# A change to a kernel

A Trainium2 kernel in Tile for eight cores. Each change is traced through the code before it is run; then its result is given, and at the end why.

## The inputs

From the reference program:

~~~python
kernel_name = 'mk_decoder_preln_d1_seqx_r4_095a4c'
~~~

The reference program's inputs, by name, type and shape, before any split over the cores:

~~~text
x: bfloat16 [4, 1024, 256]
ctx_1024: bfloat16 [4, 77, 256]
L0_attn_qkv_w: bfloat16 [768, 256]
L0_attn_qkv_b: bfloat16 [768]
L0_attn_out_w: bfloat16 [256, 256]
L0_attn_out_b: bfloat16 [256]
L0_xattn_Wq: bfloat16 [256, 256]
L0_xattn_bq: bfloat16 [256]
L0_xattn_Wk: bfloat16 [256, 256]
L0_xattn_bk: bfloat16 [256]
L0_xattn_Wv: bfloat16 [256, 256]
L0_xattn_bv: bfloat16 [256]
L0_xattn_Wo: bfloat16 [256, 256]
L0_xattn_bo: bfloat16 [256]
L0_ffn_W_router: bfloat16 [256, 8]
L0_ffn_b_router: bfloat16 [8]
L0_ffn_W1: bfloat16 [8, 256, 1024]
L0_ffn_b1: bfloat16 [8, 1024]
L0_ffn_W2: bfloat16 [8, 1024, 256]
L0_ffn_b2: bfloat16 [8, 256]
~~~

## The kernel

This version passes the check below. Lines that stand in the diff are not repeated here, as marked.

~~~python
import ml_dtypes
import numpy as np
import concourse.bass as bass
from concourse import mybir
from concourse.kernels.custom_comms.mesh import tile_mesh_allgather_device
from contextlib import ExitStack
BF = mybir.dt.bfloat16
F32 = mybir.dt.float32
AF = mybir.ActivationFunctionType
OP = mybir.AluOpType
AX = mybir.AxisListType
D, H, DH = 256, 16, 16
S, SQ, CTX = 1024, 512, 77
NE, FF = 8, 1024
I32 = mybir.dt.int32
PSUM = bass.MemoryType.PSUM
CHUNKS = ((0, 256), (256, 256))
def input_shard_spec():
    return {
        "x": (("core_a", "core_b"), None, None),
        "ctx_1024": (("core_a", "core_b"), None, None),
    }
def _tables():
    il = np.arange(128)
    q = np.zeros((128, SQ))
    kown = np.zeros((128, SQ))
    koth = np.zeros((2, 128, SQ))
    for j in range(4):
        for qb in range(4):
            sl = slice(128 * qb, 128 * qb + 128)
            q[32 * j + 16 + qb, sl] = 1
            q[32 * j + 20 + qb, sl] = 1
            q[32 * j + 24 + qb, sl] = il
            for lb in range(4):
                kl = slice(128 * lb, 128 * lb + 128)
                for tab, dist in ((kown, lb - qb), (koth[0], lb + 4 - qb), (koth[1], lb - 4 - qb)):
                    s = np.sign(dist)
                    tab[32 * j + 16 + qb, kl] = -4 * 128 * abs(dist)
                    tab[32 * j + 20 + qb, kl] = -4 * s * il
                    tab[32 * j + 24 + qb, kl] = 4 * s
        kown[32 * j + 28 : 32 * j + 30] = 1
        koth[:, 32 * j + 28 : 32 * j + 30] = 1
    slope = np.zeros((128, 4))
    for t in range(4):
        for j in range(4):
            slope[32 * j + 16 : 32 * j + 28, t] = 0.5 ** (4 * t + j)
            slope[32 * j + 28 : 32 * j + 32, t] = 1
    dist = np.abs(il[:, None] - il[None, :]).astype(np.float32)
    selb = np.zeros((128, 128))
    for j in range(4):
        selb[32 * j + 16, 32 * j : 32 * j + 32] = 1
    return q, kown, koth, slope, dist, selb
def kernel(tc, ins, outs):
    nc = tc.nc
    ins = {k: v[:] for k, v in ins.items()}
    out = outs[0][:].rearrange("b s d -> (b s) d")
    bf = lambda a: np.ascontiguousarray(a).astype(ml_dtypes.bfloat16)
    tq, tko, tkx, tslope, tdist, tselb = _tables()
    c_id = nc.inline_tensor(bf(np.eye(128)), name="c_id")
    c_q = nc.inline_tensor(bf(tq), name="c_q")
# ... lines 61 to 67 stand in the diff
    def sync(a, b):
        tc.add_manual_dep(a.ins, b.ins.name, mybir.DependencyInfo(mybir.DependencyClass.Sync, mybir.DependencyReason.DATA), reason="order")
    with ExitStack() as es:
        cst = es.enter_context(tc.tile_pool(name="cst", bufs=1))
        wk = es.enter_context(tc.tile_pool(name="wk", bufs=2))
        pp = es.enter_context(tc.tile_pool(name="pp", bufs=8))
        ps2 = es.enter_context(tc.tile_pool(name="ps2", bufs=3, space=PSUM))
        ps1 = es.enter_context(tc.tile_pool(name="ps1", bufs=1, space=PSUM))
        def C(shape, dt, name):
            return cst.tile(shape, dt, name=name)
        def big(shape, dt, name):
# ... lines 79 to 111 stand in the diff
        vaug = C([128, 8, H, 32], BF, "vaug")
        nc.gpsimd.memset(wqT[:, :, :, 16:32], 0.0)
# ... lines 114 to 151 stand in the diff
                nc.tensor.transpose(p[:, 128 * i : 128 * i + 128], wqkv[:, i, 128 * c : 128 * c + 128], ident[:])
            pv = p[:].rearrange("p (h w e) -> p h w e", h=H, w=3)
# ... lines 154 to 232 stand in the diff
            for c in range(2):
                nc.gpsimd.tensor_copy(wop[:, c, :, :, 0:16], woutr[:, c, :].rearrange("p (t j e) -> p t j e", t=4, j=4))
            for t in range(4):
                p = pt([128, 256], BF, "wT2")
# ... lines 237 to 252 stand in the diff
            wvec = C([128, 2], F32, "wvec")
            for lw, rw, dst in ((xw["Wk"], xw["Wq"], mT), (xw["Wv"], xWoT, nT)):
                p = pt([128, 2, D], F32, "mp")
                for a in range(2):
# ... lines 257 to 262 stand in the diff
                    nc.tensor.matmul(p[:, a : a + 1], xw["Wk"][:, c, 128 * a : 128 * a + 128], bqc(c), start=c == 0, stop=c == 1)
            for a in range(2):
                for c in range(2):
# ... lines 266 to 290 stand in the diff
            if chain[0] is not None:
                nosync(insts[0], chain[0])
            chain[0] = insts[-1]
        def attention(q0, Q, hooks):
            nk = 512 // Q
            nb = 8 // nk
            batches = [(t, b) for t in range(4) for b in range(nb)]
            live = {}
            accs = {}
            def scores(n):
                t, b = batches[n]
                sps = [big([128, 2, nk, Q], F32, "sp") for _ in range(2)]
                mm = []
                for kk in range(nk):
                    kb = b * nk + kk
                    for j in range(4):
                        r = 32 * j
                        mm.append(nc.tensor.matmul(sps[j // 2][:, j % 2, kk, :], kT[r : r + 32, t, kb // 4, 128 * (kb % 4) : 128 * (kb % 4) + 128], qT[r : r + 32, t, q0 : q0 + Q], start=True, stop=True, skip_group_check=True))
                pe_block(mm)
                live[n] = sps
            def exps(n):
                t, b = batches[n]
                out = []
                for pr, sp in enumerate(live[n]):
                    pe = pp.tile([128, 2, nk, Q], BF, name="pe")
                    a = nc.scalar.activation(pe[:], sp[:], AF.Exp, scale=0.25)
                    for kk in range(nk):
                        kb = b * nk + kk
                        o = 128 * kb - q0
                        if 0 <= o < Q:
                            h0 = 4 * t + 2 * pr
                            nc.gpsimd.tensor_tensor(pe[:, :, kk, o : o + 128], pe[:, :, kk, o : o + 128], ex[:, h0 : h0 + 2, :], OP.mult)
                    out.append(pe)
                live[n] = out
                return a
            def pv(n):
                t, b = batches[n]
                if b == 0:
                    accs[t] = ps1.tile([128, Q], F32, name="acc", tag="acc")
                acc = accs[t]
                pes = live.pop(n)
                mm = []
                for kk in range(nk):
                    kb = b * nk + kk
                    for j in range(4):
                        mm.append(nc.tensor.matmul(acc[32 * j : 32 * j + 32, :], vaug[:, kb, 4 * t + j, :], pes[j // 2][:, j % 2, kk, :], start=kb == 0, stop=kb == 7, skip_group_check=True))
                pe_block(mm)
                if b == nb - 1:
                    finish(t)
            def finish(t):
                acc = accs.pop(t)
                oraw = wk.tile([128, Q], BF, name="oraw")
                nc.vector.tensor_copy(oraw[:], acc[:])
                lb = pt([128, Q], F32, "lb")
                nc.tensor.matmul(lb[:], selb[:], oraw[:], start=True, stop=True)
                rl = wk.tile([128, Q], F32, name="rl")
                nc.vector.tensor_scalar(rl[:], lb[:], 1e-30, 0.0, OP.subtract, OP.max)
                nc.vector.reciprocal(rl[:], rl[:])
                nc.vector.tensor_tensor(attT[:, t, q0 : q0 + Q], oraw[:], rl[:], OP.mult)
            scores(0)
            for n in range(len(batches)):
                if n + 1 < len(batches):
                    scores(n + 1)
                a = exps(n)
                if n >= 1:
                    pv(n - 1)
                for f in hooks.get(n, ()):
                    f(a)
            pv(len(batches) - 1)
# ... lines 360 to 379 stand in the diff
                nm = wk.tile([128, 1], F32, name="nm")
                nc.vector.tensor_reduce(nm[:], p[:], AX.X, OP.max)
                nc.vector.tensor_scalar(nm[:], nm[:], -1.0 / 16, None, OP.mult)
                px = wk.tile([128, CTX], BF, name="px")
                ls = wk.tile([128, 1], F32, name="ls")
# ... lines 385 to 404 stand in the diff
                nc.vector.tensor_tensor(lg[:], p[:], brb[:], OP.add)
                m8 = wk.tile([128, 8], F32, name="m8")
                nc.vector.max(m8[:], lg[:])
                nm = wk.tile([128, 1], F32, name="nm2")
                nc.vector.tensor_scalar(nm[:], m8[:, 0:1], -1.0, None, OP.mult)
                ee = wk.tile([128, NE], F32, name="ee")
                nc.scalar.activation(ee[:], lg[:], AF.Exp, bias=nm[:])
                s2 = wk.tile([128, 1], F32, name="s2")
                nc.vector.scalar_tensor_tensor(wm[:, tt, :], lg[:], m8[:, 1:2], ee[:], OP.is_ge, OP.mult, accum_out=s2[:])
# ... lines 414 to 446 stand in the diff
            every = C([128, 8, nt * D], BF, "every%d" % k)
            nc.vector.tensor_copy(mine[:], res[:, q0 // 128 : q0 // 128 + nt, :].rearrange("p t d -> p (t d)"))
            tile_mesh_allgather_device(tc, every[:], mine[:], "R p f -> S p R f", replica_groups=[list(range(8))])
            o = out.rearrange("(r t p) d -> p r t d", r=8, p=128)
            for r in range(8):
# ... lines 452 to 473 stand in the diff
~~~

## The check

Each version is built for the chip and then run in the instruction-level simulator with its race detector on. The run must end, and the outputs must be finite and agree with the reference within bounds. A version can fail by a data race, a semaphore race, a deadlock, NaN or inf, wrong values, a read of memory that it has not written, or a refusal by the build. The simulator fills memory that was never written with NaN and refuses most reads of bytes that still belong to an earlier tile. Tile gives a tile its slot at its first write; tiles of one tag take their slots in the order in which the code first writes them, while other ready work may be reordered; a deadlock over slots is found when the kernel is built. The race detector takes semaphore waits and drains, with what follows from them, as order. Queue order serves between TensorE's matmuls and transposes, except in the row-tile case below; on another engine it does not order a compute instruction's write after an earlier compute instruction's read, whatever the distance. It also counts as data races, when nothing orders them, two engines on one PSUM bank and 32-partition quadrant, reads included; two matmuls from different row tiles of one tiling mode into one bank and quadrant; and two Pool instructions in which different Q7 cores both read or both write the same 16 partitions, the cores being counted from each operand's start partition. A wait on an engine's compute instruction covers its earlier compute instructions. Most reads of SBUF or PSUM bytes last written under another tensor's name are refused, padding included.

## Change 1, to the kernel above

~~~diff
--- before.py
+++ after.py
@@ -61,7 +61,6 @@
     c_ko = nc.inline_tensor(bf(tko), name="c_ko")
     c_kx = nc.inline_tensor(bf(tkx), name="c_kx")
     c_sl = nc.inline_tensor(tslope.astype(np.float32), name="c_sl")
-    c_dist = nc.inline_tensor(tdist, name="c_dist")
     c_selb = nc.inline_tensor(bf(tselb), name="c_selb")
     def nosync(a, b):
         tc.add_manual_dep(a.ins, b.ins.name, mybir.DependencyInfo(mybir.DependencyClass.NoSync, mybir.DependencyReason.DATA), reason="order")
@@ -79,33 +78,40 @@
             return ps2.tile(shape, dt, name=name, tag="sp")
         def pt(shape, dt, name):
             return ps1.tile(shape, dt, name=name, tag="ps1")
+        def order(insts):
+            for a, b in zip(insts, insts[1:]):
+                nosync(b, a)
+        xt = C([128, 8, D], BF, "xt")
+        wqkv = C([128, 6, D], BF, "wqkv")
+        ident = C([128, 128], BF, "ident")
+        qtab = C([128, SQ], BF, "qtab")
+        ktab = C([128, 2, SQ], BF, "ktab")
+        slope = C([128, 4], F32, "slope")
+        x = ins["x"]
         half = nc.sync.snap(nc.sync.partition_id() % 2)
-        xt = C([128, 8, D], BF, "xt")
-        x = ins["x"]
-        nc.sync.dma_start(xt[:, 0:4, :], x[0, bass.ds(half * 512, 512), :].rearrange("(t p) d -> p t d", p=128))
-        wqkv = C([128, 6, D], BF, "wqkv")
-        nc.scalar.dma_start(wqkv[:], ins["L0_attn_qkv_w"].rearrange("(i p) d -> p i d", p=128))
-        nc.sync.dma_start(xt[:, 4:8, :], x[0, bass.ds((1 - half) * 512, 512), :].rearrange("(t p) d -> p t d", p=128))
-        ident = C([128, 128], BF, "ident")
-        nc.scalar.dma_start(ident[:], c_id[:])
+        order([
+            nc.sync.dma_start(xt[:, 0:4, :], x[0, bass.ds(half * 512, 512), :].rearrange("(t p) d -> p t d", p=128)),
+            nc.sync.dma_start(xt[:, 4:8, :], x[0, bass.ds((1 - half) * 512, 512), :].rearrange("(t p) d -> p t d", p=128)),
+            nc.sync.dma_start(ktab[:, 1, :], c_kx[bass.ds(half, 1)].rearrange("o p s -> p (o s)")),
+        ])
+        order([
+            nc.scalar.dma_start(ident[:], c_id[:]),
+            nc.scalar.dma_start(wqkv[:], ins["L0_attn_qkv_w"].rearrange("(i p) d -> p i d", p=128)),
+            nc.scalar.dma_start(qtab[:], c_q[:]),
+            nc.scalar.dma_start(ktab[:, 0, :], c_ko[:]),
+        ])
+        rq = C([128, 128], BF, "rq")
+        nc.vector.memset(rq[0:32, :], 0.0)
+        qb = ins["L0_attn_qkv_b"].rearrange("(t j w e) -> t j w e", t=4, j=4, w=3)
+        disti = C([128, 128], I32, "disti")
         dist = C([128, 128], F32, "dist")
-        nc.gpsimd.dma_start(dist[:], c_dist[:])
-        qtab = C([128, SQ], BF, "qtab")
-        nc.scalar.dma_start(qtab[:], c_q[:])
-        ktab = C([128, 2, SQ], BF, "ktab")
-        nc.scalar.dma_start(ktab[:, 0, :], c_ko[:])
-        nc.sync.dma_start(ktab[:, 1, :], c_kx[bass.ds(half, 1)].rearrange("o p s -> p (o s)"))
-        slope = C([128, 4], F32, "slope")
-        nc.gpsimd.dma_start(slope[:], c_sl[:])
-        rows = C([128, 128], BF, "rows")
-        nc.vector.memset(rows[:], 0.0)
-        qb = ins["L0_attn_qkv_b"].rearrange("(t j w e) -> t j w e", t=4, j=4, w=3)
-        nc.gpsimd.dma_start(rows[70:74, :].rearrange("t (j e) -> t j e", j=4)[:, :, 0:16], qb[:, :, 0, :])
-        nc.gpsimd.dma_start(rows[0:64, :], ins["L0_ffn_b1"].rearrange("e (c f) -> (e c) f", f=128))
-        for i, n in enumerate(("L0_xattn_bq", "L0_xattn_bk", "L0_xattn_bv")):
-            nc.gpsimd.dma_start(rows[64 + 2 * i : 66 + 2 * i, :], ins[n].rearrange("(c f) -> c f", f=128))
-        bvb = C([128, H, DH], BF, "bvb")
-        nc.sync.dma_start(bvb[:], ins["L0_attn_qkv_b"].rearrange("(h w e) -> h w e", h=H, w=3)[:, 2, :].partition_broadcast(128))
+        order([
+            nc.gpsimd.iota(disti[:], [[1, 128]], base=0, channel_multiplier=-1),
+            nc.gpsimd.dma_start(rq[0:4, :].rearrange("t (j e) -> t j e", j=4)[:, :, 0:16], qb[:, :, 0, :]),
+            nc.gpsimd.dma_start(slope[:], c_sl[:]),
+            nc.gpsimd.dma_start(rq[4:8, :].rearrange("t (j e) -> t j e", j=4)[:, :, 0:16], qb[:, :, 2, :]),
+        ])
+        nc.vector.scalar_tensor_tensor(dist[:], disti[:], -1.0, disti[:], OP.mult, OP.max)
         wqT = C([128, 2, H, 32], BF, "wqT")
         wkT = C([128, 2, H, 32], BF, "wkT")
         wvT = C([128, 2, H, DH], BF, "wvT")
@@ -114,38 +120,39 @@
         nc.gpsimd.memset(wkT[:, :, :, 16:32], 0.0)
         nc.gpsimd.memset(vaug[:, :, :, 16:32], 1.0)
         def rsqrt(mv, n, tag):
-            v = wk.tile([128, n], F32, name=tag + "v", tag="rs_v")
-            y = wk.tile([128, n], F32, name=tag + "y", tag="rs_y")
-            a = wk.tile([128, n], F32, name=tag + "a", tag="rs_a")
-            u = wk.tile([128, n], F32, name=tag + "u", tag="rs_u")
+            v = wk.tile([128, n], F32, name=tag + "v", tag="rs_v", bufs=4)
+            y = wk.tile([128, n], F32, name=tag + "y", tag="rs_y", bufs=4)
+            a = wk.tile([128, n], F32, name=tag + "a", tag="rs_a", bufs=4)
+            u = wk.tile([128, n], F32, name=tag + "u", tag="rs_u", bufs=4)
             nc.vector.tensor_scalar(v[:], mv[:, :, 1], 1e-5, None, OP.add)
-            nc.vector.tensor_scalar(y[:].bitcast(I32), v[:].bitcast(I32), 1, None, OP.logical_shift_right)
-            nc.vector.tensor_scalar(y[:].bitcast(I32), y[:].bitcast(I32), -1.0, 1597463007.0, OP.mult, OP.add)
+            nc.vector.tensor_scalar(y[:].bitcast(I32), v[:].bitcast(I32), -0.5, 1597463007.0, OP.mult, OP.add)
             nc.vector.tensor_scalar(a[:], v[:], -0.5, None, OP.mult)
             for _ in range(3):
                 nc.vector.tensor_tensor(u[:], y[:], y[:], OP.mult)
                 nc.vector.tensor_tensor(u[:], u[:], a[:], OP.mult)
                 nc.vector.scalar_tensor_tensor(y[:], u[:], 1.5, y[:], OP.add, OP.mult)
             return y
-        def layernorm(src, n, dstT, name, xn=None):
-            st = wk.tile([128, n, 6], F32, name=name + "_st", tag="ln_st")
-            mv = wk.tile([128, n, 2], F32, name=name + "_mv", tag="ln_mv")
+        def layernorm(src, n, dstT, name, neng=None, eveng=None, ps=None):
+            st = wk.tile([128, n, 6], F32, name=name + "_st", tag="ln_st", bufs=4)
+            mv = wk.tile([128, n, 2], F32, name=name + "_mv", tag="ln_mv", bufs=4)
             for i in range(n):
                 nc.vector.bn_stats(st[:, i, :], src(i))
+            for i in range(n):
                 nc.vector.bn_aggr(mv[:, i, :], st[:, i, :])
             rs = rsqrt(mv, n, name)
-            if xn is None:
-                xn = wk.tile([128, n, D], BF, name=name + "_xn", tag="ln_xn")
-            p = big([128, 2, n * 128], BF, name + "_T")
+            xn = wk.tile([128, n, D], BF, name=name + "_xn", tag="ln_xn", bufs=4)
+            p = (ps or big)([128, 2, n * 128], BF, name + "_T")
             for i in range(n):
-                nc.vector.tensor_scalar(xn[:, i, :], src(i), mv[:, i, 0:1], rs[:, i : i + 1], OP.subtract, OP.mult)
+                (neng or nc.vector).tensor_scalar(xn[:, i, :], src(i), mv[:, i, 0:1], rs[:, i : i + 1], OP.subtract, OP.mult)
                 for c in range(2):
                     nc.tensor.transpose(p[:, c, 128 * i : 128 * i + 128], xn[:, i, 128 * c : 128 * c + 128], ident[:])
-            nc.vector.tensor_copy(dstT, p[:])
+            (eveng or nc.vector.tensor_copy)(dstT, p[:])
             return xn
         ex = C([128, H, 128], BF, "ex")
-        for h in range(H):
-            nc.scalar.activation(ex[:, h, :], dist[:], AF.Exp, scale=-(0.5**h))
+        def ex_heads(t):
+            for h in range(4 * t, 4 * t + 4):
+                nc.scalar.activation(ex[:, h, :], dist[:], AF.Exp, scale=-(0.5**h))
+        ex_heads(0)
         for c in range(2):
             p = big([128, 6 * 128], BF, "wT")
             for i in range(6):
@@ -154,79 +161,95 @@
             nc.scalar.copy(wqT[:, c, :, 0:16], pv[:, :, 0, :])
             nc.scalar.copy(wkT[:, c, :, 0:16], pv[:, :, 1, :])
             nc.scalar.copy(wvT[:, c], pv[:, :, 2, :])
-        cols = C([128, 128], F32, "cols")
-        colsb = C([128, 128], BF, "colsb")
-        p = big([128, 128], BF, "rowsT")
-        nc.tensor.transpose(p[:], rows[:], ident[:])
-        nc.scalar.copy(cols[:], p[:])
-        nc.scalar.copy(colsb[:], p[:])
-        b1c = lambda e, f: cols[:, e * 8 + f : e * 8 + f + 1]
-        bqc = lambda c: colsb[:, 64 + c : 65 + c]
-        bkc = lambda c: colsb[:, 66 + c : 67 + c]
-        bvc = lambda c: colsb[:, 68 + c : 69 + c]
-        qbc = lambda t: cols[:, 70 + t : 71 + t]
+        qcol = C([128, 4], F32, "qcol")
+        vcolb = C([128, 4], BF, "vcolb")
+        p = pt([128, 32], BF, "rqT")
+        nc.tensor.transpose(p[:], rq[0:32, :], ident[0:32, 0:32])
+        nc.scalar.copy(qcol[:], p[:, 0:4])
+        nc.scalar.copy(vcolb[:], p[:, 4:8])
         qT = C([128, 4, SQ], BF, "qT")
         kT = C([128, 4, 2, 512], BF, "kT")
         xnT = C([128, 2, S], BF, "xnT")
-        def prep_q(t):
-            p = big([128, 512], F32, "qp")
-            for c in range(2):
-                nc.tensor.matmul(p[:], wqT[:, c, 4 * t : 4 * t + 4, :].rearrange("p h e -> p (h e)"), xnT[:, c, 0:512], start=c == 0, stop=c == 1)
-            nc.vector.scalar_tensor_tensor(qT[:, t, :], p[:], qbc(t), qtab[:], OP.add, OP.add)
-        def prep_k(t, hf):
-            p = big([128, 512], F32, "kp")
-            for c in range(2):
-                nc.tensor.matmul(p[:], wkT[:, c, 4 * t : 4 * t + 4, :].rearrange("p h e -> p (h e)"), xnT[:, c, 512 * hf : 512 * hf + 512], start=c == 0, stop=c == 1)
-            nc.vector.scalar_tensor_tensor(kT[:, t, hf, :], ktab[:, hf, :], slope[:, t : t + 1], p[:], OP.mult, OP.add)
-        def prep_v(kb):
-            p = big([128, 2, 256], F32, "vp")
+        def prep_q(t, lo=0, n=512, ps=None):
+            p = (ps or pt)([128, n], F32, "qp")
+            for c in range(2):
+                nc.tensor.matmul(p[:], wqT[:, c, 4 * t : 4 * t + 4, :].rearrange("p h e -> p (h e)"), xnT[:, c, lo : lo + n], start=c == 0, stop=c == 1)
+            nc.vector.scalar_tensor_tensor(qT[:, t, lo : lo + n], p[:], qcol[:, t : t + 1], qtab[:, lo : lo + n], OP.add, OP.add)
+        def prep_k(t, hf, lo=0, n=512, ps=None):
+            p = (ps or pt)([128, n], F32, "kp")
+            for c in range(2):
+                nc.tensor.matmul(p[:], wkT[:, c, 4 * t : 4 * t + 4, :].rearrange("p h e -> p (h e)"), xnT[:, c, 512 * hf + lo : 512 * hf + lo + n], start=c == 0, stop=c == 1)
+            nc.vector.scalar_tensor_tensor(kT[:, t, hf, lo : lo + n], ktab[:, hf, lo : lo + n], slope[:, t : t + 1], p[:], OP.mult, OP.add)
+        def prep_v(kb, ps=None):
+            p = (ps or pt)([128, 2, 256], F32, "vp")
             for i in range(2):
                 for c in range(2):
                     nc.tensor.matmul(p[:, i, :], xnT[:, c, 128 * (kb + i) : 128 * (kb + i) + 128], wvT[:, c].rearrange("p h e -> p (h e)"), start=c == 0, stop=c == 1)
-            for i in range(2):
-                nc.vector.tensor_tensor(vaug[:, kb + i, :, 0:16], p[:, i, :].rearrange("p (h e) -> p h e", h=H), bvb[:], OP.add)
-        layernorm(lambda i: xt[:, i, :], 4, xnT[:, :, 0:512], "ln1a")
-        prep_q(0)
-        prep_k(0, 0)
-        layernorm(lambda i: xt[:, 4 + i, :], 4, xnT[:, :, 512:1024], "ln1b")
-        prep_k(0, 1)
+            nc.vector.tensor_copy(vaug[:, kb : kb + 2, :, 0:16], p[:].rearrange("p i (h e) -> p i h e", h=H))
+        layernorm(lambda i: xt[:, i, :], 2, xnT[:, :, 0:256], "ln1a")
+        prep_q(0, 0, 256, big)
+        prep_k(0, 0, 0, 256, big)
+        layernorm(lambda i: xt[:, 2 + i, :], 2, xnT[:, :, 256:512], "ln1b")
+        prep_k(0, 0, 256, 256)
         prep_v(0)
-        def bcast(src, name, n=128, eng=nc.gpsimd):
-            t = C([n, src.shape[-1]], BF, name)
-            eng.dma_start(t[:], src.partition_broadcast(n))
-            return t
+        layernorm(lambda i: xt[:, 4 + i, :], 2, xnT[:, :, 512:768], "ln1c", neng=nc.gpsimd, ps=pt)
+        layernorm(lambda i: xt[:, 6 + i, :], 2, xnT[:, :, 768:1024], "ln1d", neng=nc.gpsimd, ps=pt)
+        rows = C([128, 128], BF, "rows")
+        nc.vector.memset(rows[:], 0.0)
         selb = C([128, 128], BF, "selb")
-        nc.gpsimd.dma_start(selb[:], c_selb[:])
-        outbb = bcast(ins["L0_attn_out_b"], "outbb")
-        brb = bcast(ins["L0_ffn_b_router"], "brb")
-        bo1 = bcast(ins["L0_xattn_bo"], "bo1", n=1)
+        outb1 = C([1, D], BF, "outb1")
+        brb = C([128, NE], BF, "brb")
+        bo1 = C([1, D], BF, "bo1")
         woutr = C([128, 2, D], BF, "woutr")
-        nc.gpsimd.dma_start(woutr[:], ins["L0_attn_out_w"].rearrange("(c p) d -> p c d", p=128))
-        xw = {}
-        for n in ("Wq", "Wk", "Wv", "Wo"):
-            xw[n] = C([128, 2, D], BF, "x" + n)
-            nc.gpsimd.dma_start(xw[n][:], ins["L0_xattn_" + n].rearrange("(c p) d -> p c d", p=128))
+        xw = {n: C([128, 2, D], BF, "x" + n) for n in ("Wq", "Wk", "Wv", "Wo")}
         ctxr = C([CTX, D], BF, "ctxr")
-        nc.gpsimd.dma_start(ctxr[:], ins["ctx_1024"][0])
         wrt = C([128, 2, NE], BF, "wrt")
-        nc.gpsimd.dma_start(wrt[:], ins["L0_ffn_W_router"].rearrange("(c p) e -> p c e", p=128))
         b2t = C([NE, D], BF, "b2t")
-        nc.gpsimd.dma_start(b2t[:], ins["L0_ffn_b2"])
         ones1 = C([1, 128], BF, "ones1")
         nc.gpsimd.memset(ones1[:], 1.0)
         w1 = C([128, NE, 2, FF], BF, "w1")
         w2 = C([128, NE, 8, D], BF, "w2")
-        def load_experts(after):
+        def late_loads(after):
+            ld = [
+                (selb[:], c_selb[:]),
+                (woutr[:], ins["L0_attn_out_w"].rearrange("(c p) d -> p c d", p=128)),
+                (xw["Wo"][:], ins["L0_xattn_Wo"].rearrange("(c p) d -> p c d", p=128)),
+                (ctxr[:], ins["ctx_1024"][0]),
+                (xw["Wk"][:], ins["L0_xattn_Wk"].rearrange("(c p) d -> p c d", p=128)),
+                (xw["Wq"][:], ins["L0_xattn_Wq"].rearrange("(c p) d -> p c d", p=128)),
+                (xw["Wv"][:], ins["L0_xattn_Wv"].rearrange("(c p) d -> p c d", p=128)),
+                (rows[0:64, :], ins["L0_ffn_b1"].rearrange("e (c f) -> (e c) f", f=128)),
+            ]
+            ld += [(rows[64 + 2 * i : 66 + 2 * i, :], ins["L0_xattn_" + n].rearrange("(c f) -> c f", f=128)) for i, n in enumerate(("bq", "bk", "bv"))]
+            ld += [
+                (outb1[:], ins["L0_attn_out_b"].partition_broadcast(1)),
+                (bo1[:], ins["L0_xattn_bo"].partition_broadcast(1)),
+                (brb[:], ins["L0_ffn_b_router"].partition_broadcast(128)),
+                (wrt[:], ins["L0_ffn_W_router"].rearrange("(c p) e -> p c e", p=128)),
+                (b2t[:], ins["L0_ffn_b2"]),
+            ]
             for e in range(NE):
-                a = nc.sync.dma_start(w1[:, e], ins["L0_ffn_W1"][e].rearrange("(c p) f -> p c f", p=128))
-                nc.sync.dma_start(w2[:, e], ins["L0_ffn_W2"][e].rearrange("(c p) d -> p c d", p=128))
-                if e == 0:
-                    sync(a, after)
+                ld.append((w1[:, e], ins["L0_ffn_W1"][e].rearrange("(c p) f -> p c f", p=128)))
+                ld.append((w2[:, e], ins["L0_ffn_W2"][e].rearrange("(c p) d -> p c d", p=128)))
+            prev = None
+            for d, s in ld:
+                a = nc.sync.dma_start(d, s)
+                sync(a, after)
+                if prev is not None:
+                    nosync(a, prev)
+                prev = a
         woT = C([128, 4, 2, 128], BF, "woT")
         xWoT = C([128, 2, D], BF, "xWoT")
         gT = C([128, 2, CTX], BF, "gT")
         kbr = C([1, CTX], BF, "kbr")
         vo = C([CTX, D], BF, "vo")
+        outr = C([1, D], BF, "outr")
+        cols = C([128, 72], F32, "cols")
+        colsb = C([128, 72], BF, "colsb")
+        b1c = lambda e, f: cols[:, e * 8 + f : e * 8 + f + 1]
+        bqc = lambda c: colsb[:, 64 + c : 65 + c]
+        bkc = lambda c: colsb[:, 66 + c : 67 + c]
+        bvc = lambda c: colsb[:, 68 + c : 69 + c]
         def late_weights():
             wop = C([128, 2, 4, 4, 32], BF, "wop")
             nc.gpsimd.memset(wop[:], 0.0)
@@ -237,16 +260,29 @@
                 for i in range(2):
                     nc.tensor.transpose(p[:, 128 * i : 128 * i + 128], wop[:, i, t].rearrange("p j e -> p (j e)"), ident[:])
                 nc.vector.tensor_copy(woT[:, t].rearrange("p c o -> p (c o)"), p[:])
+                yield
+            p = pt([1, D], F32, "obp")
+            for t in range(4):
+                nc.tensor.matmul(p[:], vcolb[:, t : t + 1], woT[:, t].rearrange("p c o -> p (c o)"), start=t == 0, stop=t == 3)
+            nc.vector.tensor_tensor(outr[:], p[:], outb1[:], OP.add)
+            yield
+            p = pt([128, 128], BF, "rowsT")
+            nc.tensor.transpose(p[:], rows[:], ident[:])
+            nc.vector.tensor_copy(cols[:], p[:, 0:72])
+            nc.vector.tensor_copy(colsb[:], p[:, 0:72])
+            yield
             p = pt([128, 2, 256], BF, "wT2")
             for c in range(2):
                 for i in range(2):
                     nc.tensor.transpose(p[:, c, 128 * i : 128 * i + 128], xw["Wo"][:, i, 128 * c : 128 * c + 128], ident[:])
             nc.vector.tensor_copy(xWoT[:], p[:])
+            yield
             ctxT = C([128, 2, CTX], BF, "ctxT")
             p = pt([128, 2, CTX + 1], BF, "ctxp")
             for c in range(2):
                 nc.tensor.transpose(p[:, c, 0:CTX], ctxr[:, 128 * c : 128 * c + 128], ident[0:CTX, 0:CTX])
             nc.vector.tensor_copy(ctxT[:], p[:, :, 0:CTX])
+            yield
             mT = C([128, 2, D], BF, "mT")
             nT = C([128, 2, D], BF, "nT")
             uvec = C([128, 2], BF, "uvec")
@@ -257,6 +293,7 @@
                     for c in range(2):
                         nc.tensor.matmul(p[:, a, :], lw[:, c, 128 * a : 128 * a + 128], rw[:, c, :], start=c == 0, stop=c == 1)
                 nc.vector.tensor_copy(dst[:], p[:])
+                yield
             p = pt([128, 4], F32, "up")
             for a in range(2):
                 for c in range(2):
@@ -266,25 +303,31 @@
                     nc.tensor.matmul(p[:, 2 + a : 3 + a], xw["Wq"][:, c, 128 * a : 128 * a + 128], bkc(c), start=c == 0, stop=c == 1)
             nc.vector.tensor_copy(uvec[:], p[:, 0:2])
             nc.vector.tensor_copy(wvec[:], p[:, 2:4])
+            yield
+            p = pt([128, 2, CTX], F32, "gp")
             for a in range(2):
-                p = pt([128, CTX], F32, "gp")
-                for c in range(2):
-                    nc.tensor.matmul(p[:], mT[:, c, 128 * a : 128 * a + 128], ctxT[:, c, :], start=c == 0, stop=c == 1)
-                nc.vector.tensor_scalar(gT[:, a, :], p[:], wvec[:, a : a + 1], None, OP.add)
+                for c in range(2):
+                    nc.tensor.matmul(p[:, a, :], mT[:, c, 128 * a : 128 * a + 128], ctxT[:, c, :], start=c == 0, stop=c == 1)
+            for a in range(2):
+                nc.vector.tensor_scalar(gT[:, a, :], p[:, a, :], wvec[:, a : a + 1], None, OP.add)
+            yield
             p = pt([1, CTX], F32, "kbp")
             for c in range(2):
                 nc.tensor.matmul(p[:], uvec[:, c : c + 1], ctxT[:, c, :], start=c == 0, stop=c == 1)
             nc.vector.tensor_copy(kbr[:], p[:])
+            yield
             c2 = C([1, D], BF, "c2")
             p = pt([1, D], F32, "c2p")
             for c in range(2):
                 nc.tensor.matmul(p[:], bvc(c), xWoT[:, c, :], start=c == 0, stop=c == 1)
             nc.vector.tensor_tensor(c2[:], p[:], bo1[:], OP.add)
+            yield
             p = pt([CTX, D], F32, "vop")
             for c in range(2):
                 nc.tensor.matmul(p[:], ctxT[:, c, :], nT[:, c, :], start=c == 0, stop=False)
             nc.tensor.matmul(p[:], ones1[:, 0:CTX], c2[:], start=False, stop=True)
             nc.vector.tensor_copy(vo[:], p[:])
+            yield
         attT = C([128, 4, SQ], BF, "attT")
         chain = [None]
         def pe_block(insts):
@@ -360,20 +403,22 @@
         res = C([128, 4, D], F32, "res")
         wm = C([128, 4, NE], F32, "wm")
         xn3T = C([128, 2, SQ], BF, "xn3T")
-        def middle(q0, Q):
+        def middle(q0, Q, ps):
             tts = range(q0 // 128, (q0 + Q) // 128)
             nt = len(tts)
             for tt in tts:
-                p = pt([128, 256], F32, "op")
+                p = ps([128, 256], F32, "op")
                 for t in range(4):
-                    nc.tensor.matmul(p[:], attT[:, t, 128 * tt : 128 * tt + 128], woT[:, t].rearrange("p c o -> p (c o)"), start=t == 0, stop=t == 3)
+                    nc.tensor.matmul(p[:], attT[:, t, 128 * tt : 128 * tt + 128], woT[:, t].rearrange("p c o -> p (c o)"), start=t == 0, stop=False)
+                nc.tensor.matmul(p[:], ones1[:], outr[:], start=False, stop=True)
                 nc.vector.tensor_tensor(res[:, tt, :], p[:], xt[:, tt, :], OP.add)
-                nc.vector.tensor_tensor(res[:, tt, :], res[:, tt, :], outbb[:], OP.add)
+                yield
             xn2T = wk.tile([128, 2, Q], BF, name="xn2T")
-            layernorm(lambda i: res[:, tts[i], :], nt, xn2T[:], "ln2")
+            layernorm(lambda i: res[:, tts[i], :], nt, xn2T[:], "ln2", ps=ps)
+            yield
             for i, tt in enumerate(tts):
                 tsl = slice(128 * i, 128 * i + 128)
-                p = pt([128, CTX], F32, "xs")
+                p = ps([128, CTX], F32, "xs")
                 for c in range(2):
                     nc.tensor.matmul(p[:], xn2T[:, c, tsl], gT[:, c, :], start=c == 0, stop=False)
                 nc.tensor.matmul(p[:], ones1[:, 0:128], kbr[:], start=False, stop=True)
@@ -385,20 +430,22 @@
                 nc.scalar.activation(px[:], p[:], AF.Exp, bias=nm[:], scale=1.0 / 16, accum_out=ls[:])
                 nc.vector.reciprocal(ls[:], ls[:])
                 nc.vector.tensor_scalar(px[:], px[:], ls[:], None, OP.mult)
-                p = pt([CTX, 128], BF, "pxT")
+                p = ps([CTX, 128], BF, "pxT")
                 nc.tensor.transpose(p[:], px[:], ident[:])
                 pxT = wk.tile([CTX, 128], BF, name="pxTs")
                 nc.vector.tensor_copy(pxT[:], p[:])
-                p = pt([128, D], F32, "xo")
+                p = ps([128, D], F32, "xo")
                 for c in range(2):
                     nc.tensor.matmul(p[:], xn2T[:, c, tsl], xWoT[:, c, :], start=c == 0, stop=False)
                 nc.tensor.matmul(p[:], pxT[:], vo[:], start=False, stop=True)
                 nc.vector.tensor_tensor(res[:, tt, :], p[:], res[:, tt, :], OP.add)
-            layernorm(lambda i: res[:, tts[i], :], nt, xn3T[:, :, q0 : q0 + Q], "ln3")
+                yield
+            layernorm(lambda i: res[:, tts[i], :], nt, xn3T[:, :, q0 : q0 + Q], "ln3", ps=ps)
+            yield
             wmb = wk.tile([128, nt, NE], BF, name="wmb")
             wmT = wk.tile([NE, nt, 128], BF, name="wmT")
             for i, tt in enumerate(tts):
-                p = pt([128, NE], F32, "lg")
+                p = ps([128, NE], F32, "lg")
                 for c in range(2):
                     nc.tensor.matmul(p[:], xn3T[:, c, 128 * tt : 128 * tt + 128], wrt[:, c, :], start=c == 0, stop=c == 1)
                 lg = wk.tile([128, NE], F32, name="lgs")
@@ -414,33 +461,36 @@
                 nc.vector.reciprocal(s2[:], s2[:])
                 nc.vector.tensor_scalar(wm[:, tt, :], wm[:, tt, :], s2[:], None, OP.mult)
                 nc.vector.tensor_copy(wmb[:, i, :], wm[:, tt, :])
-                p = pt([NE, 128], BF, "wmp")
+                p = ps([NE, 128], BF, "wmp")
                 nc.tensor.transpose(p[:], wmb[:, i, :], ident[:])
                 nc.vector.tensor_copy(wmT[:, i, :], p[:])
-                p = pt([128, D], F32, "b2p")
+                p = ps([128, D], F32, "b2p")
                 nc.tensor.matmul(p[:], wmT[:, i, :], b2t[:], start=True, stop=True)
                 nc.vector.tensor_tensor(res[:, tt, :], p[:], res[:, tt, :], OP.add)
-        def experts(q0, Q):
+                yield
+        def experts(q0, Q, ps):
             tts = range(q0 // 128, (q0 + Q) // 128)
             g = 512 // Q
             for e in range(NE):
                 hT = wk.tile([128, 8, Q], BF, name="hT")
-                for f0 in range(0, 8, 2 * g):
-                    p = big([128, 2, g, Q], F32, "hp")
-                    for i in range(2 * g):
+                for f0 in range(0, 8, 2):
+                    p = ps([128, 2, Q], F32, "hp")
+                    for i in range(2):
                         for c in range(2):
-                            nc.tensor.matmul(p[:, i // g, i % g, :], w1[:, e, c, 128 * (f0 + i) : 128 * (f0 + i) + 128], xn3T[:, c, q0 : q0 + Q], start=c == 0, stop=c == 1)
-                    for i in range(2 * g):
+                            nc.tensor.matmul(p[:, i, :], w1[:, e, c, 128 * (f0 + i) : 128 * (f0 + i) + 128], xn3T[:, c, q0 : q0 + Q], start=c == 0, stop=c == 1)
+                    for i in range(2):
                         f = f0 + i
-                        if i // g:
-                            nc.scalar.activation(hT[:, f, :], p[:, i // g, i % g, :], AF.Relu, bias=b1c(e, f))
+                        if i and ps is not pt:
+                            nc.scalar.activation(hT[:, f, :], p[:, i, :], AF.Relu, bias=b1c(e, f))
                         else:
-                            nc.vector.tensor_scalar(hT[:, f, :], p[:, i // g, i % g, :], b1c(e, f), 0.0, OP.add, OP.max)
+                            nc.vector.tensor_scalar(hT[:, f, :], p[:, i, :], b1c(e, f), 0.0, OP.add, OP.max)
+                    yield
                 for i, tt in enumerate(tts):
-                    p = pt([128, D], F32, "yp")
+                    p = ps([128, D], F32, "yp")
                     for f in range(8):
                         nc.tensor.matmul(p[:], hT[:, f, 128 * i : 128 * i + 128], w2[:, e, f, :], start=f == 0, stop=f == 7)
                     nc.vector.scalar_tensor_tensor(res[:, tt, :], p[:], wm[:, tt, e : e + 1], res[:, tt, :], OP.mult, OP.add)
+                    yield
         def gather(q0, Q, k):
             nt = Q // 128
             mine = C([128, nt * D], BF, "mine%d" % k)
@@ -452,22 +502,36 @@
                 eng = (nc.sync, nc.scalar)[r % 2]
                 eng.dma_start(o[:, r, q0 // 128 : q0 // 128 + nt, :], every[:, r, :].rearrange("p (t d) -> p t d", t=nt))
         hooks = {
-            0: [lambda a: load_experts(a), lambda a: prep_v(2)],
-            1: [lambda a: prep_q(1), lambda a: prep_v(4)],
-            2: [lambda a: prep_k(1, 0), lambda a: prep_v(6)],
-            3: [lambda a: prep_k(1, 1), lambda a: prep_q(2)],
-            5: [lambda a: prep_k(2, 0)],
-            6: [lambda a: prep_k(2, 1)],
-            7: [lambda a: prep_q(3)],
+            0: [lambda a: late_loads(a), lambda a: prep_v(2), lambda a: prep_k(0, 1)],
+            1: [lambda a: prep_v(4), lambda a: prep_v(6), lambda a: prep_q(0, 256, 256)],
+            2: [lambda a: prep_q(1), lambda a: ex_heads(1)],
+            3: [lambda a: prep_k(1, 0), lambda a: prep_k(1, 1)],
+            5: [lambda a: prep_q(2), lambda a: prep_k(2, 0)],
+            6: [lambda a: prep_k(2, 1), lambda a: ex_heads(2)],
+            8: [lambda a: prep_q(3)],
             9: [lambda a: prep_k(3, 0)],
-            10: [lambda a: prep_k(3, 1)],
-            12: [lambda a: late_weights()],
+            10: [lambda a: prep_k(3, 1), lambda a: ex_heads(3)],
         }
-        for k, (q0, Q) in enumerate(CHUNKS):
-            attention(q0, Q, hooks if k == 0 else {})
-            if k > 0:
-                experts(*CHUNKS[k - 1])
-                gather(*CHUNKS[k - 1], k - 1)
-            middle(q0, Q)
-        experts(*CHUNKS[-1])
-        gather(*CHUNKS[-1], len(CHUNKS) - 1)
+        def pull(g, n):
+            for _ in range(n):
+                if next(g, "end") == "end":
+                    return False
+            return True
+        lw = late_weights()
+        for n in range(10, 16):
+            hooks.setdefault(n, []).append(lambda a: pull(lw, 3))
+        def chain_a():
+            yield from middle(*CHUNKS[0], pt)
+            yield from experts(*CHUNKS[0], pt)
+        ga = chain_a()
+        attention(*CHUNKS[0], hooks)
+        pull(lw, 99)
+        attention(*CHUNKS[1], {n: [lambda a: pull(ga, 2)] for n in range(1, 16)})
+        gb = middle(*CHUNKS[1], big)
+        more = True
+        while pull(gb, 1):
+            more = pull(ga, 3)
+        pull(ga, 999)
+        gather(*CHUNKS[0], 0)
+        pull(experts(*CHUNKS[1], big), 999)
+        gather(*CHUNKS[1], 1)
~~~

### Trace

1. The diff, hunk by hunk.
   - `c_dist` goes. `dist` now comes from `iota` into `disti` (I32 [128,128]) and a VectorE op.
   - DMA queues are chained by `order`. `rq` [128,128] BF is new, with only rows 0:32 set to zero. `bvb` is removed.
   - `rsqrt` uses one fused integer op. Layernorm tags get `bufs=4`, with optional engine and pool arguments.
   - `ex` is split by `ex_heads(t)`. `qcol` and `vcolb` come from `rqT`.
   - `prep_q` and `prep_k` take `lo`, `n`, `ps`; `prep_v` takes `ps`. Late loads move to the sync queue after `a`.
   - `late_weights`, `middle` and `experts` become generators, and `outr` replaces `outbb`.
   - Hooks and the main order are rebuilt.

2. `order`: `nosync(b, a)` for consecutive a, b. The helper is `add_manual_dep(a.ins, b.ins.name)`, and existing code calls `nosync(insts[0], chain[0])`, so the later instruction comes first. The `order` calls and `nosync(a, prev)` agree with that direction. `sync(a, after)` matches the removed `sync(a, after)`.

3. `iota` with base 0, step 1, multiplier -1 gives f - p, from -127 to 127. `scalar_tensor_tensor(dist, disti, -1.0, disti, mult, max)` gives max(-d, d) = |d| in fp32. Both inputs start at partition 0. The values are exact below 2^24. This replaces `tdist`, which is |i - j|. It closes.

4. `rq`: rows 0:32 are zeroed by VectorE, then DMAs write rows 0:4 and 4:8, columns 0:16 of each 32. The transpose reads `rq[0:32, :]` with a 32x32 identity into `[128, 32]` BF. The unwritten rows 32:128 are never read. Columns 0:4 hold q biases: partition 32j+e, as `qbc(t)` had. Columns 4:8 hold v biases in the same layout. An even count of bf16 elements, 32, suits the transpose. `qcol` is F32 as a pointer scalar.

5. Value bias: the old code added `bvb` to V. Attention weights sum to one, so attention output gains bv. Through the output projection this is bv·Wout. `vcolb[:, t]` is [128, 1] and `woT[:, t]` is laid out over 32j+e with zero rows for e ≥ 16, giving [1, 256], summed over t. The sum includes `outb1`. Adding `ones1ᵀ outr` adds the row to every token. Could the 1.0 rows of `vaug` disturb this? `attT` rows 16:32 are as before and meet zero rows of `wop`. It closes; bf16 rounding of `outr` is small.

6. `rsqrt`: formerly y = magic - (v >> 1); now `-0.5 * int(v) + 1597463007.0` in fp32. Both forms round near 2^30, and int32 output conversion of about 1.07e9 is in range. The old shift and the half differ by at most one half unit, below the fp32 rounding of 64 or 128. Three Newton steps finish it. `mv[:, :, 1]` has n = 2 columns and tags are sized to the largest tile.

7. GpSimd layernorm: `neng=nc.gpsimd` runs `tensor_scalar` on `xt`, with pointer scalars `mv` and `rs`, into `xn`, all SBUF. Operands begin at partition 0, so each Q7 core serves its own 16 partitions. `xt` is BF, `mv` and `rs` F32. No PSUM operand is involved. The evacuation stays on VectorE.

8. PSUM capacity: `ps2` has tag sp with 3 buffers sized by the [128,2,nk,Q] F32 tile, 2*2*256*4 = 4096 bytes, two banks, so six banks. `ps1` has ps1 and acc: [128,256] F32 acc is one bank. The ps1 tag must fit one bank to total eight. `prep_q` [128,512] F32 is 2048 bytes. The layernorm tile [128,2,256] BF is 1024 bytes. `experts` with `pt`: [128,2,256] F32 is 2048. `gp` [128,2,77] F32 is 616. `vp` is 2048, and `mp` existed before. All fit one bank.

9. Zero regions: in `gp`, group a=0 finishes (start c=0, stop c=1) before a=1 starts in the same bank. The second start clears bits only, and nothing later accumulates onto a=0. The same holds for `hp` with Q=256, both halves in one bank. `vp` is unchanged in form. In `hp` under `big` both halves now share a bank and ScalarE reads i=1 while VectorE reads i=0. Is that a bank conflict? The Tile rule serialises same-bank pairs of two engines within a tensor, so it is ordered. The `rqT` readers are both ScalarE.

10. Order of first writes and reads in `attention(0)`. Q=256, nk=2, nb=4, so t = n//4 and b = n%4; 16 batches.
    - `scores(0)` reads kT[t=0] blocks 0,1 (cols 0:256), written by `prep_k(0,0,0,256)`, and qT[0] 0:256.
    - Trip 0 calls `scores(1)`, blocks 2,3, written by `prep_k(0,0,256,256)`. Then hook 0: `prep_k(0,1)`.
    - Trip 1: `scores(2)` reads blocks 4,5 (kb//4=1), written by hook 0. `pv(0)` reads vaug 0,1, written by `prep_v(0)`.
    - Trip 2: `pv(1)` reads vaug 2,3 from hook 0's `prep_v(2)`. Trip 3: `pv(2)` needs 4,5 from hook 1.
    - Trip 3: `scores(4)`, t=1, blocks 0,1. It needs qT[1] from hook 2 (`prep_q(1)`), and kT[1,0]. The latter is written by `prep_k(1, 0)`, listed under hook 3. Within trip 3 the lines run `scores(n + 1)` first, hooks last. Does anything write kT[:, 1, 0] sooner?

11. The search for another writer: the early calls are `prep_k(0, 0, ...)` only; hooks 0 to 2 hold `prep_k(0, 1)`, `prep_q(1)` and no `prep_k(1, ...)`. In the old table hook 2 held `prep_k(1, 0)`, before trip 3. Now `scores(4)` is traced before `kT[:, 1, 0, :]` has any writer. Dependences follow the traced order, so the matmul has no read-after-write edge; the later write becomes a write after read. The read takes bytes never written.

12. Other trips. Trip 7: `scores(8)`, t=2, reads kT[2,0], from hook 5, and qT[2], hook 5; fine. Trip 9: `scores(10)` needs kT[2,1], hook 6. Trip 11: `scores(12)`, t=3, needs qT[3] hook 8, kT[3,0] hook 9. Trip 13 needs kT[3,1], hook 10. `ex_heads(1)` in hook 2 precedes `exps(4)`. Only t=1 is late.13. Weighing. Secondary places close: PSUM slots fit, `pull` finishes `lw` before chunk 1, and `late_loads` is traced in hook 0 before the generators read its tiles. The fault is `scores(4)` in trip 3, certain on every schedule: four matmuls per key block read `kT[r : r + 32, 1, 0, ...]` before the only writer is traced. `kT` is a one-buffer constant tile whose t=1 region holds only the NaN fill of memory never written. The forecast is a refused read of unwritten memory; if the simulator reported only the fill value, the same read would appear as NaN. A race is less likely, since Tile orders the later VectorE write behind the read.

Verdict before the run: it reads memory that it has not written, or goes out of bounds (chance of passing: 4 in 100).

### Result

The version read memory that it had not written, or went out of bounds.

~~~text
concourse.bass_interp.WorkerFailure: Worker process crashed during simulation: 1 (exit code 1), 2 (exit code 1), 3 (exit code 1), 4 (exit code 1), 5 (exit code 1), 6 (exit code 1), 7 (exit code 1), 8 (exit code 1)
Worker 1 raised RuntimeError: Attempt to read data for sbuf tensor kT_172 (id: 23) accessed memory that's uninitialized
(The other workers' errors are in this exception's `raised`, and on stderr.)
~~~

## Trying a fix

Steps 10 and 11 found this fault: the uninitialized `kT_172` in worker 1's message is `kT`, read by `scores(4)` before hook 3's `prep_k(1, 0)` is traced. That preparation must stand in hook 2, the last one before trip 3; `prep_k(1, 1)` may stay.

~~~diff
--- before.py
+++ after.py
@@ -505,6 +505,6 @@
             0: [lambda a: late_loads(a), lambda a: prep_v(2), lambda a: prep_k(0, 1)],
             1: [lambda a: prep_v(4), lambda a: prep_v(6), lambda a: prep_q(0, 256, 256)],
-            2: [lambda a: prep_q(1), lambda a: ex_heads(1)],
-            3: [lambda a: prep_k(1, 0), lambda a: prep_k(1, 1)],
+            2: [lambda a: prep_q(1), lambda a: prep_k(1, 0), lambda a: ex_heads(1)],
+            3: [lambda a: prep_k(1, 1)],
             5: [lambda a: prep_q(2), lambda a: prep_k(2, 0)],
             6: [lambda a: prep_k(2, 1), lambda a: ex_heads(2)],
~~~

`kT[:, 1, 0, :]` is now written in hook 2, before `scores(4)` in trip 3, and `kT[:, 1, 1, :]` in hook 3, before `scores(6)` in trip 5. The other `qT`, `kT`, `vaug` and `ex` writers already precede their readers. The move adds no tile and keeps the order of the `ps1` writes. What remains is a fault in the later generators, the value bias or the GpSimd layernorm that the early stop hid. Chance of passing: 86 in 100.

The patched version passed the check.

The run confirms that the refused read is gone and that nothing behind it fails the check; no hunk of the change was tested alone, and the patched version was not run on a chip. The patch cures the fault by moving the late writer, `prep_k(1, 0)`, ahead of the read in the traced order. It gives up only the later place of `prep_k(1, 0)`: hook 2 now holds two preparations and `ex_heads(1)`. The "must stand in hook 2" above is too strict: by the traced order hook 1 would serve too (not run).

## Why change 1 failed

The rule that decides the case comes from the traced order: Tile makes a read wait only for writers traced before it, and a writer traced later merely waits for the read. In the kernel before the change, hook 2 held `prep_k(1, 0)` and so protected these lines. On a chip the scores for these four heads and two blocks would be computed from whatever SBUF held, so the result would be harmed (not run).

The trace in hindsight. The forecast was right, through steps 10 and 11. Step 12's "Only t=1 is late" holds when recounted: `scores(8)` is traced in trip 7 after hook 5, `scores(12)` in trip 11 after hooks 8 and 9, and `scores(6)` in trip 5 after hook 3. Step 6 holds: the sum, near 1.07e9, has fp32 spacing 64 below 2^30 and 128 above it, so the half unit that the shift drops is far below the rounding. Step 9 leaned on Tile's same-bank serialising. The patched version keeps those lines and passes, so the value, layernorm, PSUM and bias doubts of steps 3 to 9 are settled for the check.

To carry over. When preparation calls are moved between hooks of a software-pipelined loop that traces the next batch's reads before the hooks, check for each tile slice read in the body ahead of the hooks that its writer is traced before the loop or sits in a hook at least one trip before the trip that calls its first reader.
